# A change to a kernel

A Trainium2 kernel in raw Bass. Each change is traced through the code before it is run; then its result is given, and at the end why.

## The inputs

From the reference program:

~~~python
kernel_name = 'mk_sandwich_d1_jaxref_r4_3f0395'
_drawn_inputs = setup_inputs
def setup_inputs(seed: int=0):
    np.random.seed(seed)
    _w = jnp.asarray
    def _L0_attn_setup():
        import jax, jax.numpy as jnp
        import numpy as np
        D_MODEL = 256
        N_HEADS = 16
        D_HEAD = D_MODEL // N_HEADS
        SCALE = 1.0 / np.sqrt(D_HEAD).astype(np.float32)
        def _feature_map(x):
            return jax.nn.elu(x) + 1.0
        key = jax.random.key(seed)
        ks = jax.random.split(key, 7)
        b, s = (4, 512)
        w = 1.0 / np.sqrt(D_MODEL).astype(np.float32)
        return {'x': jax.random.normal(ks[0], (b, s, D_MODEL), dtype=jnp.float32), 'Wq': jax.random.normal(ks[1], (D_MODEL, D_MODEL), dtype=jnp.float32) * w, 'Wk': jax.random.normal(ks[2], (D_MODEL, D_MODEL), dtype=jnp.float32) * w, 'Wv': jax.random.normal(ks[3], (D_MODEL, D_MODEL), dtype=jnp.float32) * w, 'Wo': jax.random.normal(ks[4], (D_MODEL, D_MODEL), dtype=jnp.float32) * w, 'Wg': jax.random.normal(ks[5], (N_HEADS, D_MODEL), dtype=jnp.float32) * w, 'bg': jax.random.normal(ks[6], (N_HEADS,), dtype=jnp.float32) * 0.02}
    _L0_attn_in = _L0_attn_setup()
    def _L0_ffn_setup():
        import jax, jax.numpy as jnp
        import numpy as np
        EXPERTS = 8
        TOP_K = 2
        def swiglu(x, w1, w2, w3):
            h = x @ w1
            return h * jax.nn.sigmoid(h) * (x @ w2) @ w3
        key = jax.random.key(seed)
        ks = jax.random.split(key, 9)
        B, S, D = (4, 512, 256)
        H = 2 * D
        s = 0.02
        x = jax.random.normal(ks[0], (B, S, D), dtype=jnp.float32)
        gate_w = jax.random.normal(ks[1], (D, EXPERTS), dtype=jnp.float32) * s
        ew1 = jax.random.normal(ks[2], (EXPERTS, D, H), dtype=jnp.float32) * s
        ew2 = jax.random.normal(ks[3], (EXPERTS, D, H), dtype=jnp.float32) * s
        ew3 = jax.random.normal(ks[4], (EXPERTS, H, D), dtype=jnp.float32) * s
        sw1 = jax.random.normal(ks[5], (D, H), dtype=jnp.float32) * s
        sw2 = jax.random.normal(ks[6], (D, H), dtype=jnp.float32) * s
        sw3 = jax.random.normal(ks[7], (H, D), dtype=jnp.float32) * s
        return {'x': x, 'gate_w': gate_w, 'ew1': ew1, 'ew2': ew2, 'ew3': ew3, 'sw1': sw1, 'sw2': sw2, 'sw3': sw3}
    _L0_ffn_in = _L0_ffn_setup()
    _d = {'L0_attn_x': _L0_attn_in['x'], 'L0_attn_Wq': _L0_attn_in['Wq'], 'L0_attn_Wk': _L0_attn_in['Wk'], 'L0_attn_Wv': _L0_attn_in['Wv'], 'L0_attn_Wo': _L0_attn_in['Wo'], 'L0_attn_Wg': _L0_attn_in['Wg'], 'L0_attn_bg': _L0_attn_in['bg'], 'L0_ffn_gate_w': _L0_ffn_in['gate_w'], 'L0_ffn_ew1': _L0_ffn_in['ew1'], 'L0_ffn_ew2': _L0_ffn_in['ew2'], 'L0_ffn_ew3': _L0_ffn_in['ew3'], 'L0_ffn_sw1': _L0_ffn_in['sw1'], 'L0_ffn_sw2': _L0_ffn_in['sw2'], 'L0_ffn_sw3': _L0_ffn_in['sw3']}
    _x0 = _d['L0_attn_x']
    _d['L0_attn_x'] = jax.random.normal(jax.random.fold_in(jax.random.key(seed), 1), (2, 2048, 256), dtype=_x0.dtype)
    del _x0
    return _d
def setup_inputs(seed=0):
    import zlib
    import numpy as np
    out = dict(_drawn_inputs(seed))
    spreads = {}
    factors = {'L0_attn_bg': 2.829}
    for name, (base, spread) in spreads.items():
        noise = np.random.default_rng([zlib.crc32(name.encode()), seed]).standard_normal(out[name].shape)
        drawn = base * np.exp(spread * noise) if base else spread * noise
        out[name] = jnp.asarray(drawn.astype(out[name].dtype))
    for name, factor in factors.items():
        out[name] = (out[name] * factor).astype(out[name].dtype)
    return out
~~~

## The kernel

This version passes the check below. Parts that the changes do not touch are left out, as marked.

~~~python
from contextlib import ExitStack
import concourse.bass as bass
from concourse import mybir
ALU = mybir.AluOpType
ACT = mybir.ActivationFunctionType
F32 = mybir.dt.float32
F16 = mybir.dt.float16
BF16 = mybir.dt.bfloat16
U32 = mybir.dt.uint32
I32 = mybir.dt.int32
AX_X = mybir.AxisListType.X
RMAX = bass.bass_isa.ReduceOp.max
EPS = 1e-5
def sandwich_kernel(nc, x, Wq, Wk, Wv, Wo, Wg, bg, gate_w, ew1, ew2, ew3, sw1, sw2, sw3, out):
    P = 128
    B, SEQ, D = x.shape
# ... lines 17 to 21 left out
    GR = HEADS // GH
    C = SEQ // P
    TOK = B * SEQ
    E = gate_w.shape[1]
    TOPK = 2
    H = ew1.shape[2]
    HC = H // P
    NE = E + 1
    HEAD = 2
    GROUPS = ((0, 2), (2, 4), (4, 9))
    TS = 64
    NU = P // TS
# ... lines 34 to 39 left out
    PAIRS, SINGLES, SLOTS = 31, 9, 32
# ... lines 41 to 44 left out
    EARLY = 6
# ... lines 46 to 49 left out
    with ctx:
        def sem(name):
            return ctx.enter_context(nc.semaphore(name))
        def sb(name, shape, dt=F32):
            return ctx.enter_context(nc.sbuf_tensor(name, shape, dt))
# ... lines 55 to 57 left out
        out_by_step = out.rearrange("b (c p) d -> c p b d", p=P)
        bank = [ctx.enter_context(nc.psum_tensor(f"bank{n}", [P, 512], F32)) for n in range(8)]
        W = sb("W", [P, NE, 3, MW])
        W16 = W[:].rearrange("p e m n -> p (e m n)").bitcast(F16).rearrange(
            "p (e m s n) -> p e m s n", e=NE, m=3, s=2)
        ident = sb("ident", [P, P])
        half_neg = sb("half_neg", [P, 2])
        wmax = sb("wmax", [P, 2, NE])
        wpart2 = sb("wpart2", [P, NE - HEAD, 3])
        w_scale = sb("w_scale", [P, 3, NE])
        tab = sb("tab", [1, 2, 2 * SLOTS], I32)
        iota8 = sb("iota8", [P, E])
        away9 = sb("away9", [P, NE])
        capoff = sb("capoff", [P, E])
        rowid = sb("rowid", [P, 1])
        total = sb("total", [P, E])
        pad_row = sb("pad_row", [P, E], U32)
        zrow = sb("zrow", [P, DX])
# ... lines 76 to 82 stand in the diff
        s_init = sem("s_init")
        s_vinit = sem("s_vinit")
        dve_chain = sem("dve_chain")
        phase_a = ExitStack()
        def sa(name, shape, dt=F32):
# ... lines 88 to 95 left out
        A = GR * B
        BATCH = 4
        NB = BATCH * B
# ... lines 99 to 151 left out
        before = sa("before", [P, E, NB + 1], BF16)
        fresh = sa("fresh", [P, E, NB + 1], BF16)
        slot = sa("slot", [P, E, NB])
# ... lines 155 to 169 left out
        S = {n: sem(n) for n in names}
# ... lines 171 to 196 left out
        def settle(eng):
            eng.nop(nofuse=True)
# ... lines 199 to 202 left out
        def need(eng, sem, n):
            if n > 0:
                eng.wait_ge(sem, n)
# ... lines 206 to 226 left out
        def share_largest(eng, spread, n):
            first, end = GROUPS[n]
            eng.wait_ge(s_wmax, n + 1)
            eng.dma_start(largest_d[n][:, :], wmax[:, 0, first:end]).then_inc(s_wlargest, 16)
# ... lines 231 to 297 left out
        def scalar_a(act, first_units):
# ... lines 299 to 371 left out
            def values(s):
                need(act, S["v_done"], s + 1)
                need(act, S["PV_done"], B * (s - 1))
                for u in range(NU):
                    own = slice(u * TS, (u + 1) * TS)
# ... lines 377 to 420 left out
        def pool_a(pool):
            made = [0]
            def link(ins):
                made[0] += 1
                ins.then_inc(s_init, 1)
                pool.wait_ge(s_init, made[0])
# ... lines 427 to 462 left out
            def rstd(rs, sh, mv, n, s, stats, ready, used):
                need(pool, S[stats], B * (s + 1))
                need(pool, S[ready], 4 * s)
                settle(pool)
                pool.tensor_scalar(ve[:, n, :], mv[s % 2][:, :, 1], EPS, None, ALU.add).then_inc(S[ready], 1)
                pool.tensor_scalar(nm[:, n, :], mv[s % 2][:, :, 0], -1.0, None, ALU.mult).then_inc(S[ready], 1)
                need(pool, S[ready], 4 * s + 1)
                need(pool, S[used], B * (s - 1))
                pool.tensor_tensor(rs[s % 2][:, :], ve[:, n, :], half_neg[:, 0:B], ALU.pow).then_inc(S[ready], 1)
                need(pool, S[ready], 4 * s + 3)
                pool.tensor_tensor(sh[s % 2][:, :], nm[:, n, :], rs[s % 2][:, :], ALU.mult).then_inc(S[ready], 1)
# ... lines 474 to 516 left out
        def tensor_a(pe, first_units):
# ... lines 518 to 569 left out
            def scores(s, b):
# ... lines 571 to 573 left out
                for g in range(GR):
                    for u in range(NU):
                        own = slice(u * TS, (u + 1) * TS)
                        for w in range(2):
                            rows = slice(w * TS, (w + 1) * TS)
                            last = mm(pA[w][own, :].rearrange("p (c g t) -> p c g t", c=4, g=GR)[:, :, g, :],
# ... lines 580 to 582 left out
            def update(s):
                need(pe, S["kd_ready"], 2 * (s + 1))
                need(pe, S["v_ready"], NU * (s + 1))
                for b in range(B):
                    for g in range(GR):
                        for r in range(HP):
                            last = mm(pU[r * 32:(r + 1) * 32, 0:NU * A * 32]
# ... lines 590 to 594 left out
            def recall(s):
# ... lines 596 to 598 left out
                for u in range(NU):
                    need(pe, S["state_ready"], NU * s + u)
                    for b in range(B):
                        for g in range(GR):
                            col = (b * GR + g) * TS
                            for r in range(HP):
                                rows = slice(r * 32, (r + 1) * 32)
                                mm(pY[u][rows, col:col + TS], state[rows, (2 * s + u) % 4, b * GR + g, :],
                                   qg[s % 2][rows, u, b, g, :], start=(b == 0 and g == 0), stop=False,
                                   skip_group_check=True)
            def attend(s, b):
                for w in range(2):
                    need(pe, S["probs_ready"], 2 * B * s + 2 * b + w + 1)
                    need(pe, S["v_ready"], NU * (s + 1))
                    for g in range(GR):
                        col = (b * GR + g) * TS
                        for even in range(2):
                            for r in (2 * w, 2 * w + 1):
                                c = (r % 2) * 2 + even
                                lo = 0 if even else DH
                                for u in range(NU):
                                    own = slice(u * TS, (u + 1) * TS)
                                    last = mm(pY[u][r * 32:(r + 1) * 32, col:col + TS],
                                              vpu[s % 2][own, u, b, g * GH + 2 * r + even, lo:lo + 2 * DH],
                                              probs[own, b, w, c, g, :], start=False, stop=(even == 1),
                                              skip_group_check=True)
# ... lines 625 to 630 left out
            def project_o(s):
                need(pe, S["yT_ready"], NU * (s + 1))
                need(pe, S["ln_ready"], B * s)
                for b in range(B):
                    for g in range(GR):
                        last = mm(pY[b][:, 0:D], yT[s % 2][:, b * GR + g, :], wT[:, 3, g, :],
                                  start=(g == 0), stop=(g == GR - 1))
                last.then_inc(S["o_done"], 1)
            def turn_xn2(s):
# ... lines 640 to 642 left out
                for k in range(KC):
                    for b in range(B):
                        last = nc.tensor.transpose(X1[:, (k * B + b) * P:(k * B + b + 1) * P],
                                                   xn2[s % XB][:, b, k * P:(k + 1) * P], ident[:, :])
                last.then_inc(S["xn2T_done"], 1)
            def route(s):
# ... lines 649 to 651 left out
                for b in range(B):
                    for k in range(KC):
                        last = mm(X0[:, b * E:(b + 1) * E], xn2T[:, k, b * P:(b + 1) * P], gw[:, k, :],
# ... lines 655 to 682 left out
        def scales(link, dve, spread, n):
            V = nc.vector
            first, end = GROUPS[n]
# ... lines 686 to 695 left out
        def vector_a(dve, first_units):
# ... lines 697 to 820 left out
            def choose(q):
                steps = slice(q * BATCH, (q + 1) * BATCH)
# ... lines 823 to 829 left out
                V.tensor_tensor(oh[:, :, :, :].rearrange("p n k e -> p (n k) e"),
                                iota8[:, :].unsqueeze(1).broadcast_to([P, NB * TOPK, E]),
                                choice_all[:, steps, :].rearrange("p c n -> p (c n)").unsqueeze(2)
                                .broadcast_to([P, NB * TOPK, E]), ALU.is_equal).then_inc(rt, 1)
# ... lines 834 to 837 left out
                V.tensor_tensor(chosen[:, :, 1:NB + 1], oh[:, :, 0, :].rearrange("p n e -> p e n"),
                                oh[:, :, 1, :].rearrange("p n e -> p e n"), ALU.add).then_inc(rt, 1)
                need(dve, rt, 7 * q + 5)
                V.tensor_tensor_scan(free2(before[:, :, :]), free2(fresh[:, :, :]), free2(chosen[:, :, :]), 0.0,
                                     ALU.mult, ALU.add).then_inc(S["chosen_ready"], 1)
            def place_rows(q):
                steps = slice(q * BATCH, (q + 1) * BATCH)
                need(dve, S["prefix_done"], q + 1)
                V.tensor_tensor(slot[:, :, :], X0[:, 64:64 + NB * E].rearrange("p (e n) -> p e n", n=NB),
                                capoff[:, :].unsqueeze(2).broadcast_to([P, E, NB]), ALU.add).then_inc(S["slot_ready"], 1)
                need(dve, S["slot_ready"], q + 1)
                V.tensor_tensor(oh[:, :, :, :], oh[:, :, :, :],
                                slot[:, :, :].rearrange("p e n -> p n e").unsqueeze(2)
                                .broadcast_to([P, NB, TOPK, E]), ALU.mult).then_inc(rt, 1)
                need(dve, rt, 7 * q + 6)
                V.tensor_reduce(place_all[:, steps, :].rearrange("p c n -> p (c n)"),
                                oh[:, :, :, :].rearrange("p n k e -> p (n k) e"), AX_X, ALU.add).then_inc(rt, 1)
                need(dve, rt, 7 * q + 7)
                V.tensor_copy(posi[:, steps, :], place_all[:, steps, :]).then_inc(S["pos_ready"], 1)
            n = [0]
            def link(ins):
                n[0] += 1
                ins.then_inc(dve_chain, 1)
                dve.wait_ge(dve_chain, n[0])
# ... lines 862 to 866 left out
            def largest_of_parts():
                dve.wait_ge(s_wpart, 3 * HEAD)
                V.tensor_reduce(wmax[:, 0, 0:HEAD], wpart[:, :, :], AX_X, ALU.max).then_inc(s_wmax, 1)
# ... lines 870 to 915 left out
            V.tensor_copy(total[:, :], X1[:, 0:E]).then_inc(s_counted, 1)
# ... lines 917 to 927 left out
        tb = sc("tb", [1, 3, 2 * SLOTS])
        tg = sc("tg", [1, 3, 2 * SLOTS, E])
# ... lines 930 to 939 left out
        gh = [[sc(f"gh{n}_{m}", [P, 512], F16) for m in range(2)] for n in range(2)]
        gl = [[sc(f"gl{n}_{m}", [P, 512], F16) for m in range(2)] for n in range(2)]
# ... lines 942 to 947 left out
        MIXED = 4
        cmb = wtmp_p[:, :, :].rearrange("p m n -> p (m n)")[:, 0:MIXED * B * D]\
            .rearrange("p (c b d) -> p c b d", c=MIXED, b=B)
        lnc = [sc(f"lnc{n}", [P, B, D]) for n in range(2)]
        lnc += [wtmp_p[:, :, :].rearrange("p m n -> p (m n)")[:, (MIXED + n) * B * D:(MIXED + n + 1) * B * D]
                .rearrange("p (b d) -> p b d", b=B) for n in range(1)]
        LN = len(lnc)
        stc = [sc(f"stc{n}", [P, B, 6]) for n in range(2)]
        mvc = [sc(f"mvc{n}", [P, B, 2]) for n in range(2)]
        vec = [sc(f"vec{n}", [P, B]) for n in range(2)]
        rsc = [sc(f"rsc{n}", [P, B]) for n in range(2)]
        shiftc = [sc(f"shiftc{n}", [P, B]) for n in range(2)]
        pH1, pH2, pYB, pT = (bank[0], bank[4]), (bank[1], bank[7]), bank[2:4], bank[5:7]
        namesB = ("late_chain pool_split xtT_done xh_ready xl_ready h1_done h2_done"
                  " ggT_done silu_ready gg_ready gh_ready gl_ready y_done yo_ready tag_ready second_ready dest_ready wrow_ready").split()
        T = {n: sem("b_" + n) for n in namesB}
# ... lines 964 to 967 left out
        U = {n: sem("c_" + n) for n in namesC}
        x1_loaded = sem("x1_loaded")
        ya_loaded = [sem(f"ya_loaded{n}") for n in range(2)]
        out_stored = [sem(f"out_stored{n}") for n in range(LN)]
        last_stored = sem("last_stored")
# ... lines 973 to 980 left out
        shared = [Unit("shared", c, 2) for c in range(C)]
# ... lines 982 to 984 left out
        NUNIT, T0 = len(units), EARLY + len(routed)
# ... lines 986 to 992 left out
        for q, t in enumerate(shared):
            t.q = q
        tile_unit = {t.j + r: t for t in routed for r in range(t.tiles)}
        def rows_upto(u):
            return sum(t.tiles if t.routed else 1 for t in units[:u + 1])
        def tags_upto(q):
            return sum(4 + t.tiles for t in routed[:q + 1])
        def halves_upto(u):
            return units[u].half0 + units[u].halves if u >= 0 else 0
        def unit_at(u):
            return units[u] if 0 <= u < NUNIT else None
# ... lines 1004 to 1015 stand in the diff
        PLAIN = (C - 2, C - 1)
        x1_of = {k: xt[k % 2][:, :, 0:D] for k in PLAIN}
        def from_bank(c):
            return order[c] > EARLY
        def sums_upto(c):
# ... lines 1021 to 1026 stand in the diff
        def expert_of(eng, t):
            if not t.routed:
                return bass.ds(0, 1)
            if t.q == 0:
                eng.wait_ge(s_tab, 1)
            return bass.ds(entry(eng, 0, t, 1, E), 1)
# ... lines 1033 to 1041 left out
        def sync_b(sp):
            def load(t):
                if t.routed:
                    if t.q == 0:
                        for s in range(C - XB, C):
                            need_dma(sp, scattered, s, B * TOPK)
                        sp.wait_ge(s_padded, 16 * E)
# ... lines 1049 to 1058 left out
                else:
                    need_dma(sp, xT_stored, t.n)
                    if t.q >= 2:
                        sp.wait_ge(T["xl_ready"], shared[t.q - 2].u + 1)
                    sp.dma_start(xsT[t.q % 2][:, :], xT_d[t.n]).then_inc(xsT_loaded[t.q % 2], 16)
            def load_rows(c):
# ... lines 1065 to 1067 left out
                need(sp, U["mix1"], sums_upto(c - 2))
                sp.dma_start(ya[c % 2].rearrange("p b k d -> p b (k d)"), yt_by_step[order[c]]).then_inc(ya_loaded[c % 2], 16)
            def load_x1():
                for n in range(2):
                    sp.wait_ge(x1_stored[n], 16 * C // 2)
                sp.wait_ge(T["xtT_done"], len(routed))
                sp.wait_ge(T["wrow_ready"], len(routed))
# ... lines 1075 to 1082 stand in the diff
                    row = sp.value_load(pad_row[0:1, e:e + 1], min_val=0, max_val=ZERO - P)
                    sp.dma_start(xs_d[bass.ds(row, P), :], zrow[:, :]).then_inc(s_padded, 16)
            sp.wait_ge(S["v_done"], C)
            load(units[0])
            load(units[1])
            yield
            for u in range(ENDS):
# ... lines 1090 to 1096 left out
                    load_rows(c)
                if u == T0 + 2:
                    load_x1()
            for c in PLAIN:
# ... lines 1101 to 1107 stand in the diff
            pe.wait_ge(S["probs_ready"], 2 * B * C)
            pe.wait_ge(S["um_ready"], C)
            pe.wait_ge(S["kd_ready"], 2 * C)
            pe.wait_ge(S["kT_ready"], C)
            def turn_x(t):
# ... lines 1113 to 1115 left out
                for k in range(KC):
                    for r in range(t.tiles):
                        last = nc.tensor.transpose(pT[t.q % 2][:, (k * t.tiles + r) * P:(k * t.tiles + r + 1) * P],
                                                   xt[t.q % 2][:, r, k * P:(k + 1) * P], ident[:, :])
                last.then_inc(T["xtT_done"], 1)
            def hidden(t, e, h):
                n = t.half0 + h
                R = t.rows
                x_h, x_l = (a[t.u % 2][:, 0:KC * R].rearrange("p (k r) -> p k r", k=KC) for a in (xh, xl))
                pe.wait_ge(T["xl_ready"], t.u + 1)
                for m, dst, done in ((0, pH1, "h1_done"), (1, pH2, "h2_done")):
                    bank_free(n, m)
                    for i in range(t.blocks):
                        c = h * t.blocks + i
                        for k in range(KC):
                            at = k * H + c * P
                            for s, a in ((0, x_h), (0, x_l), (1, x_h)):
                                last = mm(dst[n % 2][:, i * R:(i + 1) * R], W16[:, e, m, s, at:at + P], a[:, k, :],
                                          start=(k == 0 and s == 0 and a is x_h), stop=(k == KC - 1 and s == 1))
                    last.then_inc(T[done], 1)
# ... lines 1136 to 1142 left out
            def hidden_rows(t, e, m):
# ... lines 1144 to 1148 left out
                for k in range(KC):
                    for s, a in ((0, x_h), (1, x_h), (0, x_l)):
                        last = mm(dst[n % 2][:, :], a[:, k, :], W16[:, e, m, s, k * H:(k + 1) * H],
                                  start=(k == 0 and s == 0 and a is x_h), stop=(k == KC - 1 and a is x_l))
                last.then_inc(T["h1_done" if m == 0 else "h2_done"], 1)
            def turn_gated(t):
                n = t.half0
                pe.wait_ge(T["gg_ready"], n + 1)
                for c in range(HC):
                    last = nc.tensor.transpose(pH1[n % 2][:, c * P:(c + 1) * P], gg[n % 2][:, c * P:(c + 1) * P],
                                               ident[:, :])
                last.then_inc(T["ggT_done"], 1)
            def project(t, e):
                if t.u >= 2 and t.u - 2 <= T0:
                    pe.wait_ge(T["yo_ready"], rows_upto(t.u - 2))
                elif t.u >= 2:
# ... lines 1165 to 1179 stand in the diff
            hidden(one, e_of[0], 0)
            hidden(one, e_of[0], 1)
            hidden(two, e_of[1], 0)
            yield
# ... lines 1184 to 1186 left out
            project(one, e_of.pop(0))
# ... lines 1188 to 1222 left out
        def scalar_b(act):
# ... lines 1224 to 1238 left out
            def high_x(t):
                R = KC * t.rows
# ... lines 1241 to 1252 left out
            def weights_of_rows(t, e):
                x, done = xt[t.q % 2], tags_upto(t.q - 1)
                far, own, part = chosen2[:, 0, 0:t.tiles], chosen2[:, 1, 0:t.tiles], chosen2[:, 2, 0:t.tiles]
                act.wait_ge(T["tag_ready"], done + 2)
                need(act, T["wrow_ready"], t.q)
                act.activation(far, tag[:, t.j:t.j + t.tiles, 1], ACT.Abs).then_inc(T["tag_ready"], 1)
                act.wait_ge(T["tag_ready"], done + 3)
                act.activation(own, far, ACT.Relu, scale=-1.0, bias=1.0).then_inc(T["tag_ready"], 1)
                act.wait_ge(T["tag_ready"], done + 4)
                for r in range(t.tiles):
                    act.activation(part[:, r:r + 1], x[:, r, D + 3:D + 4], ACT.Identity, scale=own[:, r:r + 1],
                                   bias=x[:, r, D + 2:D + 3]).then_inc(T["tag_ready"], 1)
# ... lines 1265 to 1267 left out
            def rows_out(t, e):
                act.wait_ge(T["y_done"], t.u + 1)
# ... lines 1270 to 1276 left out
                if t.routed:
                    act.wait_ge(T["wrow_ready"], t.q + 1)
                    for r in range(t.tiles):
                        act.activation(ysh[:, ETILES + (t.j + r) % RING, :], pYB[t.u % 2][:, r * D:(r + 1) * D], ACT.Copy,
                                       scale=wrow[:, t.j + r:t.j + r + 1]).then_inc(T["yo_ready"], 1)
                else:
# ... lines 1283 to 1291 stand in the diff
            matrices = iter([(e, m) for e in range(HEAD + AHEAD, NE) for m in range(3)])
            def load_matrices():
                e, m = next(matrices, (None, None))
                if e is not None:
# ... lines 1296 to 1359 left out
        def vector_b(dve):
            V = nc.vector
            n = [0]
            def link(ins):
                n[0] += 1
                ins.then_inc(T["late_chain"], 1)
                dve.wait_ge(T["late_chain"], n[0])
            A_, M_ = ALU.add, ALU.mult
            zero = te[:, 13, :]
            tiles, pairs, cum = te[:, 0, :], te[:, 1, :], te[:, 2, :]
            used, single = te[:, 4, :], te[:, 5, :]
            ends, starts, rows = (te[:, 6, :], te[:, 7, :]), (te[:, 8, :], te[:, 9, :]), (te[:, 10, :], te[:, 11, :])
            def tiles_of_experts():
# ... lines 1373 to 1380 left out
                link(V.tensor_tensor(te[:, 3, :], cum, pairs, ALU.subtract))
                link(V.tensor_scalar(te[:, 3, :], te[:, 3, :], -1.0, float(PAIRS), M_, A_))
                link(V.scalar_tensor_tensor(used, te[:, 3, :], 0.0, pairs, ALU.max, ALU.min))
                link(V.scalar_tensor_tensor(single, used, -2.0, tiles, M_, A_))
            def rows_of_experts():
                for k, count in enumerate((used, single)):
                    link(V.tensor_tensor_scan(ends[k], count, zero, 0.0, A_, A_))
                    link(V.tensor_tensor(starts[k], ends[k], count, ALU.subtract))
                link(V.scalar_tensor_tensor(rows[0], starts[0], -float(R2), capoff[:, :], M_, A_))
                link(V.scalar_tensor_tensor(te[:, 12, :], used, float(R2), capoff[:, :], M_, A_))
                link(V.scalar_tensor_tensor(rows[1], starts[1], -float(P), te[:, 12, :], M_, A_))
# ... lines 1392 to 1409 stand in the diff
                link(V.tensor_tensor(tb[:, 0, :], tb[:, 0, :], shift, ALU.mult))
                V.scalar_tensor_tensor(tab[:, 1, :], tb[:, 0, :], float(ZERO), tb[:, 1, :], ALU.add, ALU.add)\
                 .then_inc(s_tab, 1)
            def largest_of(e, m):
                if m == 0:
                    dve.wait_ge(s_w[e], 16 * 3)
                link(V.tensor_reduce(wpart2[:, e - HEAD, m:m + 1], W[:, e, m].unsqueeze(1), AX_X, ALU.max,
                                     apply_absolute_value=True))
            def largest_of_group(n):
                first, end = GROUPS[n]
                V.tensor_reduce(wmax[:, 0, first:end], wpart2[:, first - HEAD:end - HEAD, :], AX_X, ALU.max)\
                 .then_inc(s_wmax, 1)
            pieces = [(e, m) for e in range(HEAD, NE) for m in range(3)]
            first_group = 3 * (GROUPS[1][1] - GROUPS[1][0])
            rest = pieces[first_group:]
            assert first_group == 6
            def beside(u, gap):
                turn, n = 3 * (u - 1) + gap - 1, 2 * (u - 4) + gap // 2
                if turn < 3:
                    largest_of(*pieces[2 * turn])
                    largest_of(*pieces[2 * turn + 1])
                    if turn == 2:
                        largest_of_group(1)
                elif turn == 3:
# ... lines 1434 to 1443 stand in the diff
                elif u == SHARE[1] + 1 and gap == 1:
                    scales(link, dve, spread_b[1], 2)
                elif gap != 1 and n < len(rest):
                    largest_of(*rest[n])
# ... lines 1448 to 1450 left out
            def add_rows(c):
                dve.wait_ge(U["mix1"], sums_upto(c))
                if from_bank(c):
                    a, t = cmb[:, c % MIXED].rearrange("p b d -> p (b d)"), shared[order[c]]
                    dve.wait_ge(T["y_done"], t.u + 1)
                    V.scalar_tensor_tensor(a, pYB[t.u % 2][:, :], w_scale[:, 2, 0:1], a, ALU.mult, ALU.add)\
                     .then_inc(U["mix2"], 1)
            def add_residual(c):
                need(dve, x1_loaded, 32)
                for b in range(B):
                    dve.wait_ge(U["lnc_ready"], B * c + b + 1)
                    V.tensor_tensor(lnc[c % LN][:, b, :], lnc[c % LN][:, b, :], x1_of[c][:, b, :], ALU.add)\
                     .then_inc(U["sum_ready"], 1)
            def stats_of(c):
                for b in range(B):
                    if from_bank(c):
                        dve.wait_ge(U["mix2"], bank_sums_upto(c))
                    V.bn_stats(stc[c % 2][:, b, :], cmb[:, c % MIXED, b, :]).then_inc(U["stat1"], 1)
            def spread_of(c):
                z = c % 2
                need(dve, U["shift_ready"], c - 1)
                for b in range(B):
                    dve.wait_ge(U["stat1"], B * c + b + 1)
                    settle(dve)
                    V.bn_aggr(mvc[z][:, b, :], stc[z][:, b, :]).then_inc(U["stats_ready"], 1)
# ... lines 1476 to 1481 stand in the diff
                need(dve, U["lnc_ready"], B * (c - 1))
                V.scalar_tensor_tensor(shiftc[z][:, :], mvc[z][:, :, 0], -1.0, rsc[z][:, :],
                                       ALU.mult, ALU.mult).then_inc(U["shift_ready"], 1)
            def low_g(t, h):
                n = t.half0 + h
                dve.wait_ge(T["gh_ready"], n + 1)
                need(dve, T["y_done"], t.u - 1)
                V.tensor_tensor(gl[t.u % 2][h][:, :], (pH1 if t.kind == "single" else pH2)[n % 2][:, :],
                                gh[t.u % 2][h][:, :], ALU.subtract).then_inc(T["gl_ready"], 1)
# ... lines 1491 to 1499 left out
            def low_x(t):
                R = KC * t.rows
                dve.wait_ge(T["xh_ready"], t.u + 1)
                need(dve, T["h2_done"], halves_upto(t.u - 2))
                V.tensor_tensor(xl[t.u % 2][:, 0:R], (pT if t.routed else xsT)[t.q % 2][:, 0:R],
                                xh[t.u % 2][:, 0:R], ALU.subtract).then_inc(T["xl_ready"], 1)
# ... lines 1506 to 1522 left out
            gated(two, 1, e_of[1])
            low_g(two, 1)
            beside(1, 2)
            waiting = None
# ... lines 1527 to 1532 stand in the diff
                    low_g(prev, 0)
                if waiting is not None:
                    shift(waiting)
                beside(u, 0)
# ... lines 1537 to 1565 stand in the diff
            def split(e):
                done = 11 * (e - HEAD)
                pool.wait_ge(experts_split, e - 1)
                for m in range(3):
                    pool.tensor_scalar(wtmp_p[:, m, :], W[:, e, m], w_scale[:, 1, e:e + 1], 1.0,
                                       ALU.mult, ALU.mult).then_inc(T["pool_split"], 1)
                for m in range(3):
                    pool.wait_ge(T["pool_split"], done + 3 + m)
                    settle(pool)
                    pool.tensor_copy(W16[:, e, m, 0, :], wtmp_p[:, m, :]).then_inc(T["pool_split"], 1)
                for m in range(3):
                    pool.wait_ge(T["pool_split"], done + 4 + m)
                    for k in range(2):
                        half = slice(k * MW // 2, (k + 1) * MW // 2)
                        last = m == 2 and k == 1
                        if last:
                            pool.wait_ge(T["pool_split"], done + 11)
                        pool.tensor_tensor(W16[:, e, m, 1, half], wtmp_p[:, m, half], W16[:, e, m, 0, half],
                                           ALU.subtract).then_inc(experts_split if last else T["pool_split"], 1)
            def scatter(j):
# ... lines 1586 to 1590 left out
                pool.tensor_scalar(dest[:, j:j + 1], tag[:, j, 0:1], spare[:, j % LANES:j % LANES + 1], second[:, :],
                                   ALU.min, ALU.add).then_inc(T["dest_ready"], 1)
# ... lines 1593 to 1611 left out
        def pool_c(pool):
            def add_first(c):
                need_dma(pool, ya_loaded, c)
                need(pool, U["lnc_ready"], B * (c - MIXED + 1))
                pool.tensor_tensor(cmb[:, c % MIXED], ya[c % 2][:, :, 0, :], ya[c % 2][:, :, 1, :], ALU.add)\
                    .then_inc(U["mix1"], 1)
                if not from_bank(c):
                    t = shared[order[c]]
                    pool.wait_ge(U["mix1"], sums_upto(c) - 1)
                    pool.wait_ge(T["yo_ready"], rows_upto(t.u))
                    pool.tensor_tensor(cmb[:, c % MIXED], cmb[:, c % MIXED], ysh[:, B * t.n:B * (t.n + 1), :], ALU.add)\
                        .then_inc(U["mix1"], 1)
            def rstd(c):
                pool.wait_ge(U["vare"], c + 1)
                need(pool, U["lnc_ready"], B * (c - 1))
                pool.tensor_tensor(rsc[c % 2][:, :], vec[c % 2][:, :], half_neg[:, 0:B], ALU.pow)\
                    .then_inc(U["rstd_ready"], 1)
            def finish(c):
                pool.wait_ge(U["lnc_ready"], B * (c + 1))
                pool.dma_start(out_by_step[order[c]], lnc[c % LN][:, :, :], accum_op=ALU.add)\
# ... lines 1632 to 1643 stand in the diff
                pass
        with nc.Block() as block:
            @block.sync
            def _(sp):
# ... lines 1648 to 1690 left out
~~~

## The check

Each version is built for the chip and then run in the instruction-level simulator with its race detector on. The run must end, and the outputs must be finite and agree with the reference within bounds. A version can fail by a data race, a semaphore race, a deadlock, NaN or inf, wrong values, a read of memory that it has not written, or a refusal by the build. The simulator fills memory that was never written with NaN and refuses most reads of bytes that still belong to an earlier tile.

## Change 1, to the kernel above

~~~diff
--- before.py
+++ after.py
@@ -76,7 +76,7 @@
         spare = sb("spare", [P, LANES])
         slot_f = sb("slot_f", [1, SLOTS])
         shift_f = sb("shift_f", [1, 2, SLOTS])
-        te = sb("te", [P, 14, E])
+        te = sb("te", [P, 16, E])
         te_i = sb("te_i", [P, E], I32)
         wpart = sb("wpart", [P, HEAD, 3])
         s_w = [sem(f"s_w_loaded{e}") for e in range(NE)]
@@ -1004,12 +1004,12 @@
         def projected(u):
             return [t for t, lag in ((unit_at(u - 2), 2), (unit_at(u - 1), 1))
                     if t is not None and lag == (2 if t.kind == "single" and t.u < T0 - 1 else 1)]
-        MIX0, ENDS = T0 + 3, NUNIT + 2
+        MIX0, ENDS = T0 + 2, NUNIT + 2
         straight = {t.u + 2: t.n for t in shared[EARLY + 1:]}
         kept = list(range(EARLY + 1))
         order, mixes = [], {}
         for u in range(MIX0, ENDS):
-            steps = ([kept.pop(0)] if kept and u < ENDS - 2 else []) + [straight[u]]
+            steps = ([straight[u]] if u in straight else []) + ([kept.pop(0)] if kept else [])
             mixes[u] = list(range(len(order), len(order) + len(steps)))
             order += steps
         assert sorted(order) == list(range(C)) and not kept
@@ -1021,6 +1021,8 @@
             return sum(1 if from_bank(k) else 2 for k in range(c + 1))
         def bank_sums_upto(c):
             return sum(from_bank(k) for k in range(c + 1))
+        def projected_rows(t, r):
+            return pT[0][:, 0:D] if t.u == NUNIT - 1 and r == 1 else pYB[t.u % 2][:, r * D:(r + 1) * D]
         def entry(eng, row, t, least, most):
             at = (t.kind == "single") * SLOTS + t.n
             return eng.value_load(tab[0:1, row, at:at + 1], min_val=least, max_val=most)
@@ -1075,8 +1077,9 @@
                 for c in PLAIN:
                     sp.dma_start(x1_of[c], out_by_step[order[c]]).then_inc(x1_loaded, 16)
             def store_rows(c):
-                sp.wait_ge(U["sum_ready"], B * (c - PLAIN[0] + 1))
-                sp.dma_start(out_by_step[order[c]], lnc[c % LN][:, :, :]).then_inc(last_stored, 16)
+                for b in range(B):
+                    sp.wait_ge(U["sum_ready"], B * (c - PLAIN[0]) + b + 1)
+                    sp.dma_start(out_by_step[order[c]][:, b, :], lnc[c % LN][:, b, :]).then_inc(last_stored, 16)
             def pad_experts():
                 sp.wait_ge(s_pad, 1)
                 for e in range(E):
@@ -1101,7 +1104,7 @@
                 store_rows(c)
             for n in range(LN):
                 sp.wait_ge(out_stored[n], 16 * len(range(n, PLAIN[0], LN)))
-            sp.wait_ge(last_stored, 16 * len(PLAIN))
+            sp.wait_ge(last_stored, 16 * B * len(PLAIN))
         def tensor_b(pe):
             mm = nc.tensor.matmul
             pe.wait_ge(w_low, 3)
@@ -1165,15 +1168,17 @@
                     pe.wait_ge(U["mix2"], bank_sums_upto(order.index(units[t.u - 2].n)))
                 for h in range(t.halves):
                     pe.wait_ge(T["gl_ready"], t.half0 + h + 1)
-                    for i in range(t.blocks):
+                    by_rows = t.u == NUNIT - 1 and h == t.halves - 1
+                    pieces = [(i, r) for i in range(t.blocks) for r in range(t.tiles)]
+                    for i, r in sorted(pieces, key=lambda p: p[::-1]) if by_rows else pieces:
                         c = h * t.blocks + i
-                        for r in range(t.tiles):
-                            for a, s in ((gh, 0), (gh, 1), (gl, 0)):
-                                g = a[t.u % 2][h].rearrange("p (i r t) -> p i r t", i=t.blocks, r=t.tiles)
-                                last = mm(pYB[t.u % 2][:, r * D:(r + 1) * D], g[:, i, r, :],
-                                          W16[:, e, 2, s, c * D:(c + 1) * D],
-                                          start=(c == 0 and r == 0 and a is gh and s == 0),
-                                          stop=(c == HC - 1 and a is gl), skip_group_check=True)
+                        for a, s in ((gh, 0), (gh, 1), (gl, 0)):
+                            g = a[t.u % 2][h].rearrange("p (i r t) -> p i r t", i=t.blocks, r=t.tiles)
+                            last = mm(projected_rows(t, r), g[:, i, r, :], W16[:, e, 2, s, c * D:(c + 1) * D],
+                                      start=(c == 0 and (r == 0 or t.u == NUNIT - 1) and a is gh and s == 0),
+                                      stop=(c == HC - 1 and a is gl), skip_group_check=True)
+                        if by_rows and i == t.blocks - 1 and r < t.tiles - 1:
+                            last.then_inc(T["y_done"], 1)
                 last.then_inc(T["y_done"], 1)
             one, two = units[0:2]
             e_of = {u: expert_of(pe, units[u]) for u in range(2)}
@@ -1283,9 +1288,9 @@
                     act.activation(ysh[:, B * t.n:B * (t.n + 1), :].rearrange("p r d -> p (r d)"), pYB[t.u % 2][:, :],
                                    ACT.Copy, scale=w_scale[:, 2, e]).then_inc(T["yo_ready"], 1)
             def normalise_rows(c):
-                act.wait_ge(U["shift_ready"], c + 1)
                 need_dma(act, out_stored, c - LN)
                 for b in range(B):
+                    act.wait_ge(U["shift_ready"], c + 1 + (b if c == C - 1 else 0))
                     act.activation(lnc[c % LN][:, b, :], cmb[:, c % MIXED, b, :], ACT.Identity,
                                    bias=shiftc[c % 2][:, b:b + 1], scale=rsc[c % 2][:, b:b + 1])\
                        .then_inc(U["lnc_ready"], 1)
@@ -1392,18 +1397,22 @@
             def by_slot(a):
                 return a.unsqueeze(2).broadcast_to([1, 2, SLOTS, E])
             slot = slot_f[:, :].unsqueeze(1).unsqueeze(3).broadcast_to([1, 2, SLOTS, E])
-            own, work = (tg[:, k].rearrange("p (k n) e -> p k n e", k=2) for k in (0, 1))
-            def owners_of_slots():
-                link(V.tensor_tensor(own, slot, by_slot(te[0:1, 8:10, :]), ALU.is_ge))
-                link(V.tensor_tensor(work, slot, by_slot(te[0:1, 6:8, :]), ALU.is_ge))
-                link(V.tensor_tensor(tg[:, 0], tg[:, 0], tg[:, 1], ALU.subtract))
-                link(V.tensor_reduce(tb[:, 0, :], tg[:, 0], AX_X, ALU.add))
+            passed, work = (tg[:, k].rearrange("p (k n) e -> p k n e", k=2) for k in (0, 1))
+            all_passed = tg[:, 0, :, E - 1]
+            def steps_of_rows():
+                link(V.tensor_scalar(te[:, 14:16, :], te[:, 10:12, :], -1.0, None, M_))
+                link(V.tensor_tensor(te[:, 14:16, 0:E - 1], te[:, 10:12, 1:E], te[:, 10:12, 0:E - 1], ALU.subtract))
             def experts_of_slots():
-                link(V.tensor_tensor(work, own, by_slot(te[0:1, 10:12, :]), ALU.mult))
+                link(V.tensor_tensor(passed, slot, by_slot(te[0:1, 6:8, :]), ALU.is_ge))
+                link(V.tensor_reduce(tb[:, 2, :], tg[:, 0], AX_X, ALU.add))
+                link(V.scalar_tensor_tensor(tb[:, 2, :], all_passed, -float(E), tb[:, 2, :], M_, A_))
+                link(V.tensor_scalar(tb[:, 0, :], all_passed, -1.0, 1.0, M_, A_))
+            def first_rows_of_slots():
+                first = te[0:1, 10:12, 0:1].broadcast_to([1, 2, SLOTS])
+                link(V.tensor_tensor(work, passed, by_slot(te[0:1, 14:16, :]), ALU.mult))
                 link(V.tensor_reduce(tb[:, 1, :], tg[:, 1], AX_X, ALU.add))
-                link(V.tensor_tensor(tg[:, 2], tg[:, 0], iota8[0:1, :].unsqueeze(1).broadcast_to([1, 2 * SLOTS, E]),
-                                     ALU.mult))
-                link(V.tensor_reduce(tb[:, 2, :], tg[:, 2], AX_X, ALU.add))
+                link(V.tensor_tensor(tb[:, 1, :].rearrange("p (k n) -> p k n", k=2),
+                                     tb[:, 1, :].rearrange("p (k n) -> p k n", k=2), first, A_))
             def rows_of_slots():
                 shift = shift_f[:, :, :].rearrange("p k n -> p (k n)")
                 link(V.tensor_scalar(tab[:, 0, :], tb[:, 2, :], 1.0, None, ALU.add))
@@ -1434,10 +1443,11 @@
                     tiles_of_experts()
                 elif turn == 4:
                     rows_of_experts()
+                    steps_of_rows()
                 elif turn == 5:
-                    owners_of_slots()
+                    experts_of_slots()
                 elif turn == 6:
-                    experts_of_slots()
+                    first_rows_of_slots()
                 elif turn == 7:
                     rows_of_slots()
                     scales(link, dve, spread_b[0], 1)
@@ -1476,6 +1486,29 @@
                 dve.wait_ge(U["stats_ready"], B * c + B)
                 need(dve, U["rstd_ready"], c - 1)
                 V.tensor_scalar(vec[z][:, :], mvc[z][:, :, 1], EPS, None, ALU.add).then_inc(U["vare"], 1)
+            def spread_by_rows(c):
+                z, t = c % 2, shared[order[c]]
+                dve.wait_ge(U["mix1"], sums_upto(c))
+                need(dve, U["shift_ready"], c - 1)
+                need(dve, U["rstd_ready"], c - 1)
+                for b in range(B):
+                    a = cmb[:, c % MIXED, b, :]
+                    dve.wait_ge(T["y_done"], t.u + 1 + b)
+                    V.scalar_tensor_tensor(a, projected_rows(t, b), w_scale[:, 2, 0:1], a,
+                                           ALU.mult, ALU.add).then_inc(U["mix2"], 1)
+                    dve.wait_ge(U["mix2"], bank_sums_upto(c) + b)
+                    V.bn_stats(stc[z][:, b, :], a).then_inc(U["stat1"], 1)
+                    dve.wait_ge(U["stat1"], B * c + b + 1)
+                    settle(dve)
+                    V.bn_aggr(mvc[z][:, b, :], stc[z][:, b, :]).then_inc(U["stats_ready"], 1)
+                    dve.wait_ge(U["stats_ready"], B * c + b + 1)
+                    V.tensor_scalar(vec[z][:, b:b + 1], mvc[z][:, b, 1:2], EPS, None, ALU.add).then_inc(U["vare"], 1)
+            def shift_rows(c, b):
+                z = c % 2
+                dve.wait_ge(U["rstd_ready"], c + 1 + b)
+                need(dve, U["lnc_ready"], B * (c - 1))
+                V.scalar_tensor_tensor(shiftc[z][:, b:b + 1], mvc[z][:, b, 0:1], -1.0, rsc[z][:, b:b + 1],
+                                       ALU.mult, ALU.mult).then_inc(U["shift_ready"], 1)
             def shift(c):
                 z = c % 2
                 dve.wait_ge(U["rstd_ready"], c + 1)
@@ -1527,6 +1560,8 @@
             for u in range(2, ENDS):
                 t, prev, following = unit_at(u), unit_at(u - 1), unit_at(u + 1)
                 steps = mixes.get(u, ())
+                banked = [c for c in steps if from_bank(c)]
+                evicted = [c for c in steps if not from_bank(c)]
                 if following is not None:
                     low_x(following)
                 if prev is not None and prev.kind == "single":
@@ -1537,29 +1572,31 @@
                 if t is not None:
                     e = expert_of(dve, t)
                     gated(t, 0, e)
-                if steps:
-                    add_rows(steps[0])
-                    stats_of(steps[0])
+                for c in banked if u < ENDS - 1 else ():
+                    add_rows(c)
+                    stats_of(c)
                 if t is not None and t.halves == 2:
                     low_g(t, 0)
                 beside(u, 1)
-                if steps:
-                    spread_of(steps[0])
+                for c in banked if u < ENDS - 1 else ():
+                    spread_of(c)
                 if t is not None and t.halves == 2:
                     gated(t, 1, e)
-                if len(steps) == 2:
-                    add_rows(steps[1])
-                    stats_of(steps[1])
+                for c in evicted:
+                    add_rows(c)
+                    stats_of(c)
                 if t is not None and t.halves == 2:
                     low_g(t, 1)
                 if len(steps) == 2:
-                    shift(steps[0])
-                    spread_of(steps[1])
+                    shift(banked[0])
+                for c in evicted:
+                    spread_of(c)
                 waiting = steps[-1] if steps else None
                 beside(u, 2)
-                if u == ENDS - 1:
-                    add_residual(PLAIN[0])
-            shift(C - 1)
+            spread_by_rows(C - 1)
+            shift_rows(C - 1, 0)
+            add_residual(PLAIN[0])
+            shift_rows(C - 1, 1)
             add_residual(PLAIN[1])
         def pool_b(pool):
             BETWEEN = 2
@@ -1632,12 +1669,18 @@
                     .then_inc(out_stored[c % LN], 16)
             pool.wait_ge(experts_split, E)
             for c in range(C):
-                add_first(c)
+                if c < C - 1:
+                    add_first(c)
                 if c > 0:
                     rstd(c - 1)
+                if c == C - 2:
+                    add_first(C - 1)
                 if c > 1:
                     finish(c - 2)
-            rstd(C - 1)
+            for b in range(B):
+                pool.wait_ge(U["vare"], C + b)
+                pool.tensor_tensor(rsc[(C - 1) % 2][:, b:b + 1], vec[(C - 1) % 2][:, b:b + 1], half_neg[:, 0:1], ALU.pow)\
+                    .then_inc(U["rstd_ready"], 1)
         phase_b.close()
         def finish(late):
             for _ in late:
~~~

### Trace

1. Hunks in order.
- `te` grows from 14 to 16 rows; rows 14:16 are new.
- `MIX0` becomes `T0 + 2`; `steps` puts the straight step before the kept one. `order`, `mixes` and `from_bank` change.
- New `projected_rows`: row 1 of the last unit goes to `pT[0][:, 0:D]` (bank 5).
- `store_rows` stores per `b`; the `last_stored` target doubles.
- `project`: the last unit is reordered by rows, gets a second `start`, and an extra `y_done` increment.
- `normalise_rows`: the `shift_ready` wait moves into the `b` loop.
- The slot tables are rewritten (`tg`, `tb`, `te`), and `beside` calls them.
- New `spread_by_rows` and `shift_rows` touch `cmb`, `stc`, `mvc`, `vec`, `rsc`, `shiftc`, `mix2`, `stat1`, `stats_ready`, `vare`.
- The DVE loop splits into `banked` and `evicted`; new tail.
- `pool_c`: `add_first(C - 1)` moves earlier; the last `rstd` runs per `b`.

2. Schedule. B=2, C=16, EARLY=6. `shared[q]` for q≥6 has u = T0+q−6, so NUNIT = T0+10 and ENDS = T0+12. `straight` maps T0+3..T0+11 to n=7..15, and `kept` is 0..6. u=T0+2 gives [0]; T0+3..T0+8 give [7,1],[8,2]..[12,6]; T0+9..T0+11 give [13],[14],[15]. So order = 0,7,1,8,2,9,3,10,4,11,5,12,6,13,14,15, the assert holds, and `from_bank` is true for c=1,3,..,11,13,14,15. `bank_sums_upto(15)`=9.

3. DVE order. At u=T0+2 the evicted c=0 gets stats and spread, `waiting`=0. At T0+3: `shift(0)`, stats(1), spread(1), stats(2), `shift(1)`, spread(2), `waiting`=2. Every counter still rises in c order, so the thresholds `B*c+b+1` and `c+1` name the same instructions. Single steps 13 and 14 are shifted through `waiting` at T0+10 and T0+11. At T0+11 the banked work is skipped for c=15, which the tail handles.

4. Does the earlier start form a cycle? `load_rows(c)` on SP (its loop header and its own first lines are left out) needs, in its printed lines, `mix1` of c−2. `add_first(c)` for an evicted c needs `yo_ready` of `shared[order[c]]`; the latest is n=6 at u=T0, needed at c=12. `add_first(15)`, moved before `finish(12)`, needs `lnc_ready`≥24, normalise(11), which needs `out_stored` of c=8, issued at pool trip 10. It follows `rstd(13)`. `load_rows(15)` needs `mix1` of c=13, already given. PE `project` for unit u waits `mix2` for unit u−2, added at DVE trip u after `gated(t, 0)`, while project(u) needs `gl_ready` of u from later in that trip. No cycle appears in the printed waits.

5. Can PE overwrite bank 5 while another engine reads it? `pT` is read by `low_x` and `high_x` only for routed units, the last at u=T0−1. DVE finishes `low_x` before it issues `low_g` of the last unit, on which PE waits (`gl_ready`); `low_x` itself waits `xh_ready`, and `xl_ready` is waited on by PE in `hidden`. Ten units separate the accesses, and those waits order them. Of the other users of bank 5 in phase B, PE's own `turn_x` is printed; any further ones would be in left-out lines.

6. PSUM flags for the last unit. At h=0, pieces (0,0),(0,1),(1,0),(1,1): `start` fires at c=0 for r=0 in `pYB` and for r=1 in bank 5. The Trainium skill, "PSUM — Partial Sum Buffer", states that a first matmul clears bits only in its own bank, so the two groups do not disturb each other. At h=1 the sorted order is r=0 for both i, then the increment, then r=1. The increments sit on different matmuls. `y_done` reaches t.u+1 after row 0 and t.u+2 after row 1, matching `t.u + 1 + b`. DVE reads `pYB` while PE writes bank 5: different banks, so no collision.

7. `spread_by_rows(15)` counts. `mix2` stands at 8; b=0 makes 9 and waits 9+0; b=1 makes 10 and waits 10. `stat1`: 30→31→32 against 31, 32. `stats_ready` likewise. `vare`: 15→16→17; pool waits `C + b` = 16, 17. `rstd_ready`: 15 after `rstd(14)`, then 16, 17, against `c + 1 + b`. `shift_ready`: 15→16→17, against ACT's 16, 17. Each count agrees, and each semaphore has one incrementing engine.

8. Does the new pool tail overwrite `rsc[1]` too early? The removed `rstd(C - 1)` carried `need(pool, lnc_ready, B*(c-1))` = 28, which protects ACT's read of `rsc[1]` in normalise(13). The new loop lacks that wait. At pool trip c=15, `finish(13)` executes `pool.wait_ge(U["lnc_ready"], B * (c + 1))` = 28 before the tail. That line closes it. DVE's read in `shift(13)` is covered by the `shift_ready`≥14 wait ahead of the `vare` increments.

9. Other reuse in the tail. `mvc[1]` was read by `shift(13)` (wait `shift_ready`≥14) and by pool through `vec[1]` (wait `rstd_ready`≥14). `stc[1]` was read by `bn_aggr` of c=13, completed under the `stats_ready` waits. `shiftc[1]` waits `lnc_ready`≥28. `cmb[3]` is written by `add_first(15)` and read after `mix1`≥`sums_upto(15)`. Columns b=0 and b=1 are distinct elements, so the b=1 writes do not touch what pool or ACT reads for b=0.

10. Residual and stores. `add_residual(14)` waits `lnc_ready` 29, 30, given by normalise(14) after `shift(14)`, issued earlier. `sum_ready` goes 1..4; SP waits 1, 2, 3, 4. `last_stored` totals 4×16 = 64 = `16 * B * len(PLAIN)`, waited only at the full sum. ACT's `need_dma(out_stored, c - LN)` remains ahead of both activations.

11. Slot tables. `steps_of_rows` reads rows 10:12, written in `rows_of_experts` just before, and writes all of 14:16 (−rows), then columns 0..E−2 with differences, with `link` between. `passed[e]` = slot ≥ ends[e]. The sum of passed is the owner index, since starts[e] = ends[e−1]. With all passed the sum is 8, minus 8 gives 0, and `tb[:, 0]` = 1−1 = 0, as before for unowned slots. `tb[:, 1]` = rows[0] + the telescoped differences = rows[owner]; with all passed it is rows[0] + rows[7] − rows[0] − rows[7] = 0. Values are integers in fp32 and exact. The middle lines of `rows_of_slots` are partly left out; `tb` rows 0..2 hold the same values as before on entry.

12. Operands. All table operands start at partition 0. `all_passed` is a 2-D view with stride E; `first` is a 3-D broadcast. The new `scalar_tensor_tensor` has one PSUM tensor input, with an SBUF pointer scalar, which the limit of one PSUM input allows. `te` grows by 64 bytes per partition; the SBUF total cannot be formed from the printed lines.

13. Weighing. No fault follows from the printed lines. The riskiest new access is the pool's per-`b` write of `rsc[1]` without its own `lnc_ready` wait, closed by the wait for 28 in `finish(13)`. Next come the bank 5 write, ordered through `xl_ready` and `gl_ready`, and the unprinted SP loop. The forecast is a pass.

Verdict before the run: it passes the check (chance of passing: 80 in 100).

### Result

The version passed the check.

## Why change 1 passed

A near version failed with a data race:

~~~text
PsumBankConflict: PSUM bank conflict (core 0): DVE READ(bank3) and the earlier PE WRITE(bank3) both use PSUM bank 3, partitions 0-31, and nothing orders them: the earlier instruction is PE instruction #6431 and engine DVE is only synchronized with PE instructions through #6425.
Prior Instruction I-27075 :  PE Matmult out=[dt.float32@bank3_set+256:[[512, 128], [1, 256]]] in=[dt.float16@W_set+4864:[[55296, 128], [1, 256]], dt.float16@gl1_1_set+384:[[512, 128], [1, 128]]] start_tensor_calc=False stop_tensor_calc=True tile_size=(128, 128) tile_position=(0, 0)  update:S[b_y_done]++1
[cut]
~~~

From that version to this one:

~~~diff
--- before.py
+++ after.py
@@ -1022,4 +1022,6 @@
         def bank_sums_upto(c):
             return sum(from_bank(k) for k in range(c + 1))
+        def projected_rows(t, r):
+            return pT[0][:, 0:D] if t.u == NUNIT - 1 and r == 1 else pYB[t.u % 2][:, r * D:(r + 1) * D]
         def entry(eng, row, t, least, most):
             at = (t.kind == "single") * SLOTS + t.n
@@ -1173,7 +1175,6 @@
                         for a, s in ((gh, 0), (gh, 1), (gl, 0)):
                             g = a[t.u % 2][h].rearrange("p (i r t) -> p i r t", i=t.blocks, r=t.tiles)
-                            last = mm(pYB[t.u % 2][:, r * D:(r + 1) * D], g[:, i, r, :],
-                                      W16[:, e, 2, s, c * D:(c + 1) * D],
-                                      start=(c == 0 and r == 0 and a is gh and s == 0),
+                            last = mm(projected_rows(t, r), g[:, i, r, :], W16[:, e, 2, s, c * D:(c + 1) * D],
+                                      start=(c == 0 and (r == 0 or t.u == NUNIT - 1) and a is gh and s == 0),
                                       stop=(c == HC - 1 and a is gl), skip_group_check=True)
                         if by_rows and i == t.blocks - 1 and r < t.tiles - 1:
@@ -1494,5 +1495,5 @@
                     a = cmb[:, c % MIXED, b, :]
                     dve.wait_ge(T["y_done"], t.u + 1 + b)
-                    V.scalar_tensor_tensor(a, pYB[t.u % 2][:, b * D:(b + 1) * D], w_scale[:, 2, 0:1], a,
+                    V.scalar_tensor_tensor(a, projected_rows(t, b), w_scale[:, 2, 0:1], a,
                                            ALU.mult, ALU.add).then_inc(U["mix2"], 1)
                     dve.wait_ge(U["mix2"], bank_sums_upto(c) + b)
~~~

The weak spot is the early read of the last unit's projection. The added `last.then_inc(T["y_done"], 1)` releases DVE once row 0 is complete, while PE still owes row 1 the 2×3 = 6 matmuls of the last half. The deciding rule is in the Trainium skill, "PSUM — Partial Sum Buffer": two engines on one bank and quadrant collide even on disjoint columns. The message applies the same rule.

In the near version both rows lay in `pYB[t.u % 2]`, bank 3. The named write, `bank3_set+256` from `gl1_1_set+384`, is row 1's final matmul: 256 = D, 384 = 3×128. DVE is synchronized through #6425, six short of #6431. The reader is cut from the message; it is likely the `scalar_tensor_tensor` of `spread_by_rows` at b=0.

`projected_rows` sends row 1 to `pT[0][:, 0:D]`, bank 5, so the b=0 read has bank 3 alone, and the b=1 read waits for `t.u + 1 + b`, given by the final matmul. The term `r == 0 or t.u == NUNIT - 1` gives bank 5 its own `start`; dropping it was not run. `add_rows` still reads a shared bank, protected by a `y_done` that fires only after both rows. The pass is the simulator's; no chip run is shown.

The trace in hindsight. Step 6 decided it: DVE reads `pYB` while PE writes bank 5, and each bank has its own `start`. One sentence of step 11 is false: `rows_of_slots` is printed whole, its start in the diff and its last lines in the kernel, so no middle lines are left out; the step's conclusion stands. Step 13 ranked the `rsc[1]` write first; the fault that a run shows is the bank sharing closed in step 6, which step 13 did not list.

Left-out lines carried step 2 (unit numbering), step 4 (the SP loop and the first lines of `load_rows`), step 5 (the body of `high_x`, other users of bank 5), step 6 (two blocks, two tiles) and step 11 (the start of `tiles_of_experts` and the contents of `slot_f`). The pass settles these for the simulator, and the SBUF total of step 12 for the build. The offset 384 agrees with step 6's shapes.

To carry over. When a change adds an early semaphore increment so that another engine can read part of a matmul output while later matmuls still run, check which PSUM bank and quadrant each part occupies, since disjoint columns do not separate them. A part moved to another bank needs its own `start` where earlier matmuls left that bank's bits set and it is not zeroed first, and that bank's earlier readers must be ordered before it.
